# A change to a kernel

A Trainium2 kernel in raw Bass. Each change is traced through the code before it is run; then its result is given, and at the end why.

## The inputs

From the reference program:

~~~python
kernel_name = 'mk_cond_resid_d4_seqx_r4_0da226'
~~~

The reference program's inputs, by name, type and shape:

~~~text
x: float32 [2, 1024, 256]
cond_64: float32 [2, 64]
fside_16xSxS_0: float32 [16, 1024, 1024]
mask_BxS_bf1: bool [2, 1024]
mask_BxS_bk0: bool [2, 1024]
L0_cond_g_norm: float32 [256]
L0_cond_Wq: float32 [256, 1024]
L0_cond_Wkv: float32 [256, 128]
L0_cond_q_scale: float32 [64]
L0_cond_k_scale: float32 [64]
L0_cond_null_attn_bias: float32 [16]
L0_cond_w0: float32 [1, 256]
L0_cond_b0: float32 [256]
L0_cond_g0: float32 [256]
L0_cond_w1: float32 [256, 256]
L0_cond_b1: float32 [256]
L0_cond_g1: float32 [256]
L0_cond_w2: float32 [256, 16]
L0_cond_b2: float32 [16]
L0_cond_Wout: float32 [1024, 256]
L0_cond_g_out: float32 [256]
L1_cond_g_in: float32 [256]
L1_cond_null_attn_bias: float32 [16]
L1_cond_Wq: float32 [256, 1024]
L1_cond_Wkv: float32 [256, 128]
L1_cond_Wo: float32 [1024, 256]
L1_cond_g_out: float32 [256]
L2_cond_wt: float32 [8, 256]
L2_cond_wg: float32 [8, 64]
L2_cond_w_gate: float32 [8, 256, 128]
L2_cond_w_up: float32 [8, 256, 128]
L2_cond_w_down: float32 [8, 128, 256]
L2_cond_sw_gate: float32 [256, 256]
L2_cond_sw_up: float32 [256, 256]
L2_cond_sw_down: float32 [256, 256]
L3_cond_wt: float32 [8, 256]
L3_cond_wg: float32 [8, 64]
L3_cond_w_gate: float32 [8, 256, 128]
L3_cond_w_up: float32 [8, 256, 128]
L3_cond_w_down: float32 [8, 128, 256]
L3_cond_sw_gate: float32 [256, 256]
L3_cond_sw_up: float32 [256, 256]
L3_cond_sw_down: float32 [256, 256]
~~~

## The kernel

This version passes the check below. Parts that the changes do not touch are left out, as marked.

~~~python
import concourse.bass as bass
from concourse import mybir
from contextlib import ExitStack
F32 = mybir.dt.float32
F16 = mybir.dt.float16
I32 = mybir.dt.int32
U8 = mybir.dt.uint8
ALU = mybir.AluOpType
ACT = mybir.ActivationFunctionType
AX = mybir.AxisListType.X
P = 128
B, S, D = 2, 1024, 256
H, DH = 16, 64
INNER = H * DH
TILES = S // P
KC = D // P
HU = 4
HG = H // HU
UNITS = HG * B
STEPS = 2 * TILES
UW = HU * DH
# ... lines 22 to 27 left out
WS = 256.0
# ... lines 29 to 32 left out
class Plan:
    def __init__(self):
        self.steps = STEPS * UNITS * HU
        self.groups = []
        self.first_group = []
        for n in range(self.steps):
            self.first_group.append(len(self.groups))
            nk = self.tile(n) + 1
            first = nk if nk <= 2 else (nk + 1) // 2
            self.groups.append((n, 0, first))
            if first < nk:
                self.groups.append((n, first, nk - first))
        self.first_group.append(len(self.groups))
    def tile(self, n):
        return (n // (UNITS * HU)) % TILES
    def layer(self, n):
        return n // (UNITS * HU * TILES)
    def unit(self, n):
        return n // HU
    def of(self, n):
        return range(self.first_group[n], self.first_group[n + 1])
    def at(self, n):
        return list(self.of(n)) if 0 <= n < self.steps else []
    def groups_done(self, n):
        return self.first_group[n + 1]
def model(nc, a, out):
    plan = Plan()
    N = plan.steps
    ctx = ExitStack()
    with ctx:
        def sb(name, shape, dt=F32):
            return ctx.enter_context(nc.sbuf_tensor(name, shape, dt))
        def pb(name, shape):
            return ctx.enter_context(nc.psum_tensor(name, shape, F32))
        def sem(name):
            return ctx.enter_context(nc.semaphore(name))
        table = nc.dram_tensor("rel_table", (H, TAB), F32).ap()
        x = sb("x", [P, B * TILES, D])
        bias = sb("bias", [P, 2, HU, S])
        moe_w = sb("moe_w", [P, 7680])
        wq = [sb(f"wq{i}", [P, 2, KC, INNER], F16) for i in range(2)]
        wkv = [sb(f"wkv{i}", [P, 2, KC, 2 * DH], F16) for i in range(2)]
        wo = [sb(f"wo{i}", [P, 2, INNER // P, D], F16) for i in range(2)]
        stage = sb("stage", [P, 2, 2048])
        k_a = [sb(f"k_a{i}", [P, B, S], F16) for i in range(2)]
        k_b = [sb(f"k_b{i}", [P, B, S], F16) for i in range(2)]
        v_s = [sb(f"v_s{i}", [P, B * TILES, 2, DH], F16) for i in range(2)]
# ... lines 80 to 86 stand in the diff
        xt = sb("xt", [P, 2, 2, B, KC, P], F16)
        xn = sb("xn", [P, B, D])
        st6 = sb("st6", [P, B, 6])
        mv = sb("mv", [P, B, 2])
        rstd = sb("rstd", [P, B])
        k_d = sb("k_d", [P, B, 2 * DH])
        k_sq = sb("k_sq", [P, B, DH])
        k_ss = sb("k_ss", [P, B])
        k_r = sb("k_r", [P, B])
        biased = sb("biased", [P, 2, S])
        probs = sb("probs", [P, 2, S])
        p_hi = sb("p_hi", [P, 4, 4 * P], F16)
        p_lo = sb("p_lo", [P, 4, 4 * P], F16)
        neg_null = sb("neg_null", [P, 4, HU])
        neg_max = sb("neg_max", [P, 2, HU])
        rows = sb("rows", [P, 2, HU])
        d_null = sb("d_null", [P, HU])
        p_null = sb("p_null", [P, HU])
        denom = sb("denom", [P, HU])
        r_den = sb("r_den", [P, HU])
        o_null = sb("o_null", [P, HU, DH])
        o_raw = sb("o_raw", [P, HU, DH])
        o_n = sb("o_n", [P, HU, DH])
        o_16 = sb("o_16", [P, 2, UW], F16)
        ot = sb("ot", [P, 2, UW // P, P], F16)
        ident16 = sb("ident16", [P, P], F16)
        y_acc = sb("y_acc", [P, B, D])
        y_st = sb("y_st", [P, 6])
        y_mv = sb("y_mv", [P, 2])
        y_rs = sb("y_rs", [P, 1])
        y_s = sb("y_s", [P, D])
        ident = sb("ident", [P, P])
        mhalf = sb("mhalf", [P, 16])
        k_scale = sb("k_scale", [P, DH])
        q_scale = sb("q_scale", [P, DH])
        null_b = [sb(f"null_b{i}", [P, H]) for i in range(2)]
        null_k = sb("null_k", [P, DH])
        null_kd = sb("null_kd", [P, DH])
# ... lines 125 to 130 stand in the diff
        null_r = sb("null_r", [P, 1])
        g_in = [sb(f"g_in{i}", [P, KC]) for i in range(2)]
        g_out = [sb(f"g_out{i}", [P, D]) for i in range(2)]
        mask_words = probs[:, 0, :].bitcast(I32).rearrange("p (l n) -> p l n", l=2)
        mask8 = probs[:, 0, :].bitcast(U8).rearrange("p (l n) -> p l n", l=2)
        ones64 = moe_w[0:G, 6240:6368]
        w1_sb = moe_w[:, 2560:3072].rearrange("p (k n) -> p k n", k=KC)
        w2_sb = moe_w[:, 3072:3104].rearrange("p (k n) -> p k n", k=KC)
        b2_sb = sb("b2_sb", [H, 1])
        rel_i = sb("rel_i", [P, TILES], I32)
        rel_f = sb("rel_f", [P, TILES])
        r_st = sb("r_st", [P, 2, 6])
        r_mv = sb("r_mv", [P, 2, 2])
        r_rs = sb("r_rs", [P, 2])
        rel_v = sb("rel_v", [P, TILES])
        rel_rs = sb("rel_rs", [P, TILES])
        cross = sb("cross", [P, 1])
        g1_c = sb("g1_c", [P, KC])
        g_ws = sb("g_ws", [P, KC])
        g_rows = sb("g_rows", [3 * KC, P])
        rh = moe_w[:, 0:512].rearrange("p (k n) -> p k n", k=2)
        re = moe_w[:, 512:1024].rearrange("p (k n) -> p k n", k=2)
        rht = moe_w[:, 1024:1536].rearrange("p (c k n) -> p c k n", c=KC, k=2)
        rvec = moe_w[:, 3104:4128].rearrange("p (v n) -> p v n", v=4)
        junk = moe_w[:, 4128:4384]
        turned_re = re.rearrange("p c n -> p (c n)").rearrange("p (c n) -> p c n", c=KC)
        tab = moe_w[0:H, 4384:4384 + TAB]
        xr = moe_w[:, 7168:7680].bitcast(F16).rearrange("p (a b c n) -> p a b c n", a=2, b=B, c=KC)
        wt_n = moe_w[0:E, 5536:6048].rearrange("p (l n) -> p l n", l=2)
        wg_n = moe_w[0:E, 6048:6176].rearrange("p (l n) -> p l n", l=2)
        cond_n = moe_w[0:B, 6176:6240]
        wt_s = sb("wt_s", [P, 2, 2, KC, E], F16)
        wt_f = sb("wt_f", [P, 2, KC, E])
        wg_t = sb("wg_t", [G, 2, E])
        cond_t = sb("cond_t", [G, B])
        cond_b = moe_w[0:G, 6368:6624].rearrange("p (b n) -> p b n", b=B)
        lg_half = sb("lg_half", [P, 2, B, E])
        place = sb("place", [P, E])
        mx_hi, mx_lo = (t_[:, :, :].rearrange("p a (k n) -> p a k n", k=KC) for t_ in (k_a[0], k_b[0]))
        gl = [sb(f"gl{i}", [P, CHUNK, E]) for i in range(6)]
        gm = [sb(f"gm{i}", [P, CHUNK]) for i in range(6)]
        comb = sb("comb", [P, 2, CHUNK, E])
        g_t = biased[:, 0, 0:512]
        g_l = biased[:, 1, 0:512]
        h_f = probs[:, :, 0:512]
        h_hi, h_lo = p_hi, p_lo
        moe_h = [moe_w[:, :].bitcast(F16),
                 bias[:, :, :, :].rearrange("p a h n -> p (a h n)")[:, 0:7680].bitcast(F16)]
        def moe_view(layer, hl, off, n):
            base = 2 * off_base[off]
            size = off_size[off]
            return moe_h[layer][:, base + hl * size: base + hl * size + n]
        sizes = {"gate": 2048, "up": 2048, "down": 2048, "sgate": 512, "sup": 512, "sdown": 512}
        off_base, off_size, at = {}, {}, 0
        for name, size in sizes.items():
            off_base[name], off_size[name] = at, size
            at += size
        sc = [pb(f"sc{i}", [P, S]) for i in range(2)]
        tp = [pb(f"tp{i}", [P, 512]) for i in range(2)]
        op = pb("op", [P, 512])
        aux = pb("aux", [P, 512])
# ... lines 192 to 198 stand in the diff
            return sum(queries_by_dma(i) for i in range(u % 2, u + 1, 2))
        def by_dma(u):
            return u // UNITS >= TILES + TILES // 2
        def dma_turns(u):
            return sum(by_dma(i) for i in range(u + 1))
        def pe_turns(u):
            return u + 1 - dma_turns(u)
        def halves_last(u):
            return sum(not halves_first(i) for i in range(u))
        def outputs_read(eng, u):
            if by_dma(u):
                eng.wait_ge(s_turn, 16 * dma_turns(u))
            else:
                eng.wait_ge(s["ot"], pe_turns(u))
        def heads(t, e):
            return t.rearrange("p (c e q) -> p e c q", e=2, q=P)[:, e]
        def null_of(u):
            if u < NU // 2:
                return neg_null[:, u % 4, :]
            T, at_ = divmod(u, UNITS)
            return null_t[:, T % 2, at_ % B, at_ // B * HU:(at_ // B + 1) * HU]
        def free_banks(n):
            return 0 <= n < N - 4 and all(plan.tile(i) < TILES // 2 for i in range(n + 1, n + 4))
        def banks(n):
            if free_banks(n):
                return sc[1][:, 512:1024] if n % HU == 0 else aux, sc[n % 2][:, 512:1024]
            return aux, tp[0] if n < 0 else aux
        def sems(part, names):
            return {name: sem(part + "_" + name) for name in names.split()}
# ... lines 228 to 230 left out
        s = sems("attn", """scores bias biased probs
                    pt p_hi p_lo pv
                    q_proj q_sq q_ss q_nd q_na q_t q_hi q_lo q_dup wnk null_t null
                    q_high q_low x_st x_rs xn xt xt_hi xt_lo xr_hi xr_lo kv kv_act kv_r kv_d kv_v k_dup kt k_hi k_lo
# ... lines 235 to 239 left out
        pool_chain = sem("pool_chain")
# ... lines 241 to 243 left out
        s_queries = [sem(f"queries_turned{i}") for i in range(2)]
# ... lines 245 to 296 left out
        for jn, (loads, *_rest) in enumerate(jobs):
            so_far[jn % 2] += 16 * len(loads)
            stage_value.append(so_far[jn % 2])
        def kv_acts(T):
            return 5 * min(T + 1, TILES) + 3 * max(0, T + 1 - TILES)
        def load_at(jn):
            return 4 * (jn - 3) + 1 + (TILES * HG // 2 if jn >= 6 else 0)
        def y_adds(u):
            T, at_ = divmod(u, UNITS)
            return T * (UNITS - B) + max(0, at_ - B + 1)
        def load_job(eng, jn):
            if jn >= 2:
                eng.wait_ge(job_done, job_end[jn - 2])
            if jn in (3, 6):
                eng.wait_ge(s["wnk"], jn // 3)
            for src, at_, (c, n_) in jobs[jn][0]:
                eng.dma_start(stage[:, jn % 2, at_:at_ + c * n_].rearrange("p (c n) -> p c n", c=c),
                              src).then_inc(s_stage[jn % 2], 16)
        def turn_outputs(eng, u):
            if not by_dma(u):
                return
            eng.wait_ge(s["o_n"], u + 1)
            eng.wait_ge(s["y"], u)
            eng.dma_start_transpose(ot[:, :, :, :].rearrange("p h c q -> p (h c) q"),
                                    o_16[:, :, :].rearrange("p h n -> p (h n)")).then_inc(s_turn, 16)
        def turn_queries(eng, u):
            if not (u < NU and queries_by_dma(u)):
                return
            eng.wait_ge(s["q_low"], query_turns(u))
# ... lines 326 to 332 stand in the diff
            if r == 0:
                eng.wait_ge(setup["pad"], 1)
            eng.wait_ge(setup["tab"], r + 1)
            eng.dma_start(table[:, c0:c0 + w], tab[:, c0:c0 + w]).then_inc(table_in, 16)
        def load_bias(eng, g):
            step, hg = g // HG, g % HG
            layer, t = step // TILES, step % TILES
            w = P * (t + 1)
            if g >= 2:
                eng.wait_ge(s["biased"], UNITS // HG * HU * (g - 1))
            if layer == 0:
                if g % (2 * HG) == 0:
                    eng.wait_ge(table_in, 16 * (g // (2 * HG) + 1))
                src = bass.AP(table.tensor, hg * HU * TAB + (TILES - 1 - t) * P, [[1, P], [TAB, HU], [1, w]])
            else:
                src = a["fside_16xSxS_0"][hg * HU:(hg + 1) * HU, t * P:(t + 1) * P, 0:w]\
                    .rearrange("h p j -> p h j")
            eng.dma_start(bias[:, g % 2, :, 0:w], src).then_inc(s_bias[g % 2], 16)
        HEAD_LOADS = 5
        LATE_LOADS = 3
        NU = N // HU
        U0 = NU // 2
        STEP_N = UNITS * HU
        FIRST, LAST = -20, N + 8
        LINE, ACTIVE, TURN, MIX, SCALE, TURN2, OUT = range(7)
        ROUND = {0: (LINE, 0), 1: (LINE, 1), 6: (ACTIVE, 0), 7: (TURN, 0), 8: (MIX, 0), 11: (MIX, 1),
                 14: (SCALE, 0), 19: (TURN2, 0), 20: (OUT, 0)}
        TANH_AT, ROOT_AT = 2, 12
        IDLE_TURNS = {-7: 4, -5: 8, -4: 2, -3: 2, -2: 2, -1: 2}
# ... lines 362 to 374 left out
        def _(sp):
# ... lines 376 to 378 left out
            for i, pre in ((0, "L2_cond_"), (1, "L3_cond_")):
                sp.dma_start(wt_n[:, i, :], a[pre + "wt"]).then_inc(s_in["moe"], 16)
                sp.dma_start(wg_n[:, i, :], a[pre + "wg"]).then_inc(s_in["moe"], 16)
            sp.dma_start(x_sb[:, :, 0, :], x_in[:, :, 0, :]).then_inc(s_in["x"], 16)
            load_job(sp, 0)
            sp.dma_start(w1_sb[:, :, :], a["L0_cond_w1"].rearrange("(k p) n -> p k n", p=P)).then_inc(s_in["w1"], 16)
            load_job(sp, 1)
            sp.dma_start(w2_sb[:, :, :], a["L0_cond_w2"].rearrange("(k p) n -> p k n", p=P)).then_inc(s_in["w2"], 16)
            sp.dma_start(b2_sb[:, :], a["L0_cond_b2"].rearrange("(h a) -> h a", a=1)).then_inc(s_in["w2"], 16)
            for i, v in enumerate(("mask_BxS_bf1", "mask_BxS_bk0")):
                mk = a[v]
                sp.dma_start(mask_words[DH:P, i, :], bass.AP(mk.tensor, mk.offset, [[0, DH], [1, B * S // 4]]))\
                    .then_inc(s_in["mask"], 16)
            sp.wait_ge(s_stage[1], 16)
            sp.dma_start(g_out[0][:, :], bcast(a["L0_cond_g_out"], D)).then_inc(s_in["late"], 16)
            sp.dma_start(g_out[1][:, :], bcast(a["L1_cond_g_out"], D)).then_inc(s_in["late"], 16)
            sp.dma_start(null_b[1][:, :], bcast(a["L1_cond_null_attn_bias"], H)).then_inc(s_in["late"], 16)
            for b in range(B):
                sp.dma_start(x_sb[:, b, 1:TILES, :], x_in[:, b, 1:TILES, :]).then_inc(s_in["x1"], 16)
            load_job(sp, 2)
            write_table(sp, 0)
            load_bias(sp, 0)
            load_bias(sp, 1)
            n_jobs = 3
            for g in range(2, STEPS * HG):
                if g % HG == 0 and g <= 3 * HG:
                    write_table(sp, g // HG)
                turn_queries(sp, 2 * g - 2)
                turn_outputs(sp, 2 * g - 5)
# ... lines 408 to 414 stand in the diff
            for u in range(2 * STEPS * HG - 5, NU):
                turn_queries(sp, u + 3)
                turn_outputs(sp, u)
            for jn in range(n_jobs + 1, len(jobs)):
                load_job(sp, jn)
            for ch in range(CHUNKS):
                for half in range(2):
                    sp.wait_ge(f["y"], CHUNK * EB * (CHUNKS + ch + 1) - 2 * (1 - half))
                    bt, t0 = divmod(ch * CHUNK + 2 * half, TILES)
                    sp.dma_start(out[bt, t0 * P:(t0 + 2) * P, :].rearrange("(t p) n -> p t n", p=P),
                                 x[:, ch * CHUNK + 2 * half:ch * CHUNK + 2 * half + 2, :]).then_inc(f["out"], 16)
            sp.wait_ge(f["out"], 2 * 16 * CHUNKS)
        @block.gpsimd
        def _(pool):
            gp = nc.gpsimd
            chain = [0]
            def link(ins):
                chain[0] += 1
                ins.then_inc(pool_chain, 1)
                pool.wait_ge(pool_chain, chain[0])
            gp.memset(mhalf[:, :], -0.5).then_inc(setup["mhalf"], 1)
            link(gp.memset(ident[:, :], 0.0))
            gp.affine_select(out=ident[:, :], in_=ident[:, :], compare_op=ALU.not_equal, fill=1.0, base=0,
                             pattern=[[-1, P]], channel_multiplier=1).then_inc(setup["ident"], 1)
            pool.wait_ge(setup["ident"], 1)
            gp.tensor_copy(ident16[:, :], ident[:, :]).then_inc(setup["ident16"], 1)
            link(gp.iota(rel_i[:, :], [[-P, TILES]], base=S - 1, channel_multiplier=-1))
            gp.tensor_copy(rel_f[:, :], rel_i[:, :]).then_inc(setup["rel"], 1)
            gp.memset(ones64[:, :], 1.0).then_inc(setup["ones"], 1)
# ... lines 444 to 457 left out
            def low_half(n):
                jn, hi, lo, at_, w, gain, gc = pieces[n]
                pool.wait_ge(setup["half"], (2, 4 if at_ % INNER < UW else 6, 7 + at_ // 1024)[jn])
                gp.tensor_tensor(lo, stage[:, jn % 2, at_:at_ + w], hi, ALU.subtract).then_inc(job_done, 1)
            def piece(n):
# ... lines 463 to 465 left out
                if gain is None:
                    link(gp.tensor_scalar(src, src, WS, 1.0, ALU.mult, ALU.mult))
                else:
                    link(gp.tensor_scalar(src, src, g_in[gain][:, gc:gc + 1], WS, ALU.mult, ALU.mult))
                link(gp.tensor_copy(hi, src))
                gp.tensor_tensor(lo, src, hi, ALU.subtract).then_inc(job_done, 1)
# ... lines 472 to 476 left out
            def lo_of(en):
                pool.wait_ge(f["h_hi"], en + 1)
                gp.tensor_tensor(h_lo[:, en % 4, :], h_f[:, en % 2, :], h_hi[:, en % 4, :], ALU.subtract)\
                    .then_inc(f["h_lo"], 1)
            def query_copy(u):
                if queries_by_dma(u):
                    pool.wait_ge(s_queries[u % 2], 16 * pair_turns(u))
# ... lines 484 to 493 left out
            for n in range(FIRST, LAST):
# ... lines 495 to 516 left out
                if k == 1 and 1 <= m <= NU:
# ... lines 518 to 524 left out
                    if halves_first(u):
# ... lines 526 to 528 left out
                        last = gp.tensor_tensor(o_16[:, 1, :], o_f, o_16[:, 0, :], ALU.subtract)
                    last.then_inc(s["o_n"], 1)
                if k == 2 and 0 <= m + 3 < U0:
                    u = m + 3
                    pool.wait_ge(s["q_ss"], u + 1)
                    if u >= 1:
                        pool.wait_ge(s["q_nd"], u)
                    link(gp.tensor_tensor(q_r2[:, u % 2, :], q_ss[:, :], mhalf[:, 0:HU], ALU.pow))
                    link(gp.tensor_scalar(q_r2[:, u % 2, :], q_r2[:, u % 2, :], 1e12 / WS, 1.0, ALU.min, ALU.mult))
                    pool.wait_ge(s["q_na"], u + 1)
                    q_h = q_n[:, u % 2, :].rearrange("p (h d) -> p h d", h=HU)
                    gp.tensor_tensor(q_h, q_h, q_r2[:, u % 2, :].unsqueeze(2).to_broadcast([P, HU, DH]), ALU.mult)\
                        .then_inc(s["q_nd"], 1)
# ... lines 542 to 548 left out
                if k == 3 and -2 <= m < 0:
                    pool.wait_ge(s["q_nd"], m + 4)
                    pool.wait_ge(job_done, split[0])
                    query_copy(m + 2)
                if k == 3 and 0 <= m < NU:
                    u = m
                    pool.wait_ge(s["probs"], HU * (u + 1))
                    gp.tensor_tensor(d_null[:, :], neg_max[:, u % 2, :], null_of(u), ALU.subtract)\
# ... lines 557 to 569 left out
                if k == 3 and 0 <= m + 2 < U0:
                    u = m + 2
                    T, at_ = divmod(u, UNITS)
# ... lines 573 to 575 left out
                    gp.tensor_tensor(null_of(u), null_of(u), null_b[0][:, hs], ALU.subtract).then_inc(s["null"], 1)
                for T in range(STEPS):
# ... lines 578 to 582 left out
                    if n == n0 - 11 and T < TILES:
                        pool.wait_ge(s["kv_act"], kv_acts(T))
                        link(gp.tensor_tensor(k_r[:, :], k_ss[:, :], mhalf[:, 0:B], ALU.pow))
                        gp.tensor_scalar(k_r[:, :], k_r[:, :], 1e12 / WS, 1.0, ALU.min, ALU.mult)\
# ... lines 587 to 590 left out
                if k == 0 and 2 <= m <= NU + 1 and (m - 2) % UNITS >= B:
# ... lines 592 to 601 left out
                for p_ in range(STEPS * B):
                    T, bt = divmod(p_, B)
                    mu = T * UNITS + (HG - 1) * B + bt
# ... lines 605 to 620 left out
                if k == 1 and job_end[2] <= split[0] < job_end[9]\
                        and n >= max(2 * STEP_N, 2 * HU * load_at(pieces[split[0]][0])):
# ... lines 623 to 628 left out
                    if split[0] == job_end[8]:
                        pool.wait_ge(s["q_proj"], U0)
# ... lines 631 to 638 left out
        def _(act):
            ac = nc.scalar
# ... lines 641 to 650 left out
            def table_tanh(r):
                act.wait_ge(setup["root"], 1 if r == 0 else 2)
                act.wait_ge(setup["u"], 2 * r + 2)
                for i in range(2):
                    k_ = TILES - 2 - 2 * r + i
                    ac.activation(re[:, i, :], rh[:, i, :], ACT.Tanh, scale=rel_rs[:, k_:k_ + 1])\
                        .then_inc(setup["tanh"], 1)
            def table_turned(r, bank):
                act.wait_ge(setup["pt"], 2 * r + 1)
                ac.activation(rht.rearrange("p c k n -> p (c k n)"), bank, ACT.Copy).then_inc(setup["t"], 1)
            def table_tanh2(r, bank):
# ... lines 662 to 664 left out
                for kc in range(KC):
                    ac.activation(turned_re[:, kc, :], bank[:, kc * 2 * P:(kc + 1) * 2 * P], ACT.Tanh,
                                  scale=g1_c[:, kc:kc + 1]).then_inc(setup["tanh2"], 1)
            halves = [0]
            def weight_half(jn, kc, per, c0, c1):
# ... lines 670 to 672 left out
                ac.activation(src, src, ACT.Copy, scale=g_ws[:, kc:kc + 1]).then_inc(act_chain, 1)
                halves[0] += 1
                act.wait_ge(act_chain, halves[0])
                ac.activation(dst, src, ACT.Copy).then_inc(setup["half"], 1)
            def out_half(c):
                act.wait_ge(s_stage[0], stage_value[2])
                src = stage[:, 0, c * 1024:(c + 1) * 1024]
                ac.activation(src, src, ACT.Copy, scale=WS).then_inc(act_chain, 1)
                halves[0] += 1
                act.wait_ge(act_chain, halves[0])
                ac.activation(flat(wo[0][:, 0])[:, c * 1024:(c + 1) * 1024], src, ACT.Copy).then_inc(setup["half"], 1)
# ... lines 684 to 686 left out
            def x_hi(cn):
                for kc, bank in enumerate(first_banks(cn)):
# ... lines 689 to 691 left out
                    ac.activation(mx_hi[:, cn % 2, kc, :], bank, ACT.Copy).then_inc(f["xt_hi"], 1)
            def gate_exp(cn):
                act.wait_ge(f["shifted"], cn + 1)
                ac.activation(gl[1][:, :, :], gl[0][:, :, :], ACT.Exp).then_inc(f["exp"], 1)
            def tenth(en):
# ... lines 697 to 699 left out
                ac.activation(g_t, sc[en % 2][:, 0:512], ACT.Copy, scale=0.01 / WS).then_inc(f["tenth"], 1)
            def half(en):
# ... lines 702 to 704 left out
                ac.activation(h_hi[:, en % 4, :], h_f[:, en % 2, :], ACT.Copy).then_inc(f["h_hi"], 1)
            for n in range(FIRST, LAST):
# ... lines 707 to 711 left out
                if n == -12:
                    for c0, c1 in ((0, UW), (UW, INNER)):
# ... lines 714 to 720 left out
                first, second = banks(n)
                i = n + 1
                if 0 <= i < N:
                    w = P * (plan.tile(i) + 1)
                    u = plan.unit(i)
                    act.wait_ge(s["biased"], i + 1)
                    if i == 0:
                        act.wait_ge(setup["penalty"], 2)
                    if i >= 2:
                        act.wait_ge(s["pt"], plan.groups_done(i - 2))
                    if i % HU == 0 and u >= 2:
                        act.wait_ge(s["denom"], u - 1)
                    ac.activation(probs[:, i % 2, 0:w], biased[:, i % 2, 0:w], ACT.Exp,
                                  bias=neg_max[:, u % 2, i % HU:i % HU + 1], scale=-1.0,
                                  accum_out=rows[:, u % 2, i % HU:i % HU + 1]).then_inc(s["probs"], 1)
                if k == 0 and 0 <= m - 2 < NU:
                    u = m - 2
                    act.wait_ge(s["y"], u + 1)
                    if u % UNITS < B:
                        if u >= UNITS:
                            act.wait_ge(s["x_new"], (u // UNITS - 1) * B + u % B + 1)
                        dst = y_acc[:, u % B, :]
                    else:
                        if y_adds(u) >= 2:
                            act.wait_ge(s["y_acc"], y_adds(u) - 1)
                        dst = y_s[:, :]
                    ac.activation(dst, first[:, 0:D], ACT.Copy, scale=1.0 / WS).then_inc(s["y_s"], 1)
                if k == 3 and 0 <= m + 2 < NU and not queries_by_dma(m + 2):
                    u = m + 2
                    act.wait_ge(s["q_t"], u + 1)
                    if u >= 2:
                        act.wait_ge(s["scores"], HU * (u - 1))
                    for e in range(2):
# ... lines 754 to 759 stand in the diff
                    if u < U0:
                        if u >= 1:
                            act.wait_ge(s["q_ss"], u)
# ... lines 763 to 775 stand in the diff
                        n0 = T * STEP_N
                        layer, t = divmod(T, TILES)
                        if n == n0 - 15:
                            act.wait_ge(s["xt"], T + 1)
                            if T >= 2:
                                act.wait_ge(s["q_proj"], UNITS * (T - 1))
                            ac.activation(xt[:, T % 2, 0, :, :, :].rearrange("p b c n -> p (b c n)"), second[:, :], ACT.Copy)\
                                .then_inc(s["xt_hi"], 1)
                            if layer == 0:
                                if T >= 1:
                                    act.wait_ge(s["q_proj"], UNITS * T)
                                ac.activation(xr[:, 0, :, :, :].rearrange("p b c n -> p (b c) n"),
                                              turned(second.rearrange("p (c n) -> p c n", n=P)), ACT.Copy)\
                                    .then_inc(s["xr_hi"], 1)
                        if n == n0 - 11:
                            act.wait_ge(s["kv"], T + 1)
                            if T >= 1:
                                act.wait_ge(s["kt"], T)
                            kv_ps = second[:, 0:B * 2 * DH].rearrange("p (b n) -> p b n", b=B)
                            if layer == 0:
                                for bt in range(B):
                                    ac.activation(k_sq[:, bt, :], kv_ps[:, bt, 0:DH], ACT.Square,
                                                  accum_out=k_ss[:, bt:bt + 1]).then_inc(s["kv_act"], 1)
                                    ac.activation(k_d[:, bt, 0:DH], kv_ps[:, bt, 0:DH], ACT.Copy).then_inc(s["kv_act"], 1)
                            else:
                                for i_ in range(2):
                                    ac.activation(k_d[:, :, i_ * DH:(i_ + 1) * DH], kv_ps[:, :, 0:DH], ACT.Copy,
                                                  scale=1.0 / WS).then_inc(s["kv_act"], 1)
                            ac.activation(v_s[layer][:, t::TILES, 0, :], kv_ps[:, :, DH:2 * DH], ACT.Copy, scale=1.0 / WS)\
                                .then_inc(s["kv_act"], 1)
                        if n == n0 - 7:
                            act.wait_ge(s["kt"], T + 1)
                            ac.activation(k_a[layer][:, :, t * P:(t + 1) * P],
                                          second[:, 0:B * P].rearrange("p (b n) -> p b n", b=B), ACT.Copy)\
                                .then_inc(s["k_hi"], 1)
                    if k == 2 and 0 <= m - 1 < NU and not by_dma(m - 1):
                        u = m - 1
                        act.wait_ge(s["ot"], pe_turns(u))
                        if halves_first(u):
                            o_t = second.bitcast(F16)[:, 0:2 * UW].rearrange("p (c q) -> p c q", q=P)
                            ac.activation(ot[:, :, :, :].rearrange("p h c q -> p (h c) q"),
                                          turned(o_t) if u < U0 else o_t, ACT.Copy).then_inc(s["ot_in"], 1)
                        else:
                            o_t = second[:, 0:UW].rearrange("p (c q) -> p c q", q=P)
                            ac.activation(ot[:, 0, :, :], turned(o_t) if u < U0 else o_t, ACT.Copy)\
# ... lines 821 to 829 left out
                for j in range(max(1, len(now))):
                    if j < len(now):
# ... lines 832 to 836 left out
                        ac.activation(p_hi[:, gi % 4, 0:nb * P], tp[gi % 2][:, 0:nb * P], ACT.Copy)\
# ... lines 838 to 840 left out
                if k == 3 and 0 <= m < NU:
# ... lines 842 to 845 left out
                    ac.activation(p_null[:, :], d_null[:, :], ACT.Exp).then_inc(s["p_null"], 1)
# ... lines 847 to 865 left out
        def _(dve):
# ... lines 867 to 872 left out
            def table_vectors():
# ... lines 874 to 881 left out
                for i in range(2):
                    last = ve.tensor_scalar(rvec[:, i, :], rvec[:, i, :], r_mv[:, i, 0:1], 0.5, ALU.subtract, ALU.mult)
# ... lines 884 to 914 left out
            def table_scale(r):
                dve.wait_ge(setup["rstd"], r + 1)
                for i in range(2):
                    last = ve.tensor_scalar(rh[:, i, :], rh[:, i, :], r_mv[:, i, 0:1], r_rs[:, i:i + 1],
                                            ALU.subtract, ALU.mult)
# ... lines 920 to 930 left out
            def row_gains(src):
                dve.wait_ge(setup["gt"], 1)
                ve.tensor_scalar(g_ws[:, :], src[:, 0:KC], WS, None, ALU.mult)
# ... lines 934 to 939 left out
            def x_lo(cn, kc):
                bank = first_banks(cn)[kc]
                dve.wait_ge(f["xt_hi"], KC * cn + kc + 1)
                ve.tensor_tensor(mx_lo[:, cn % 2, kc, :], bank, mx_hi[:, cn % 2, kc, :], ALU.subtract)\
                    .then_inc(f["xt_lo"], 1)
            def over_e(t_):
                return t_[:, :].unsqueeze(2).to_broadcast([P, CHUNK, E])
            def gate_shift(cn):
# ... lines 948 to 950 left out
                link(ve.scalar_tensor_tensor(gl[2][:, :, :], logit_bank(cn).rearrange("p (t e) -> p t e", t=CHUNK),
                                             0.5 / WS, lg_half[:, layer, bt, :].unsqueeze(1).to_broadcast([P, CHUNK, E]),
                                             ALU.mult, ALU.add))
                link(ve.reduce_max(gm[0][:, :], gl[2][:, :, :], AX))
                ve.tensor_tensor(gl[0][:, :, :], gl[2][:, :, :], over_e(gm[0]), ALU.subtract).then_inc(f["shifted"], 1)
# ... lines 956 to 972 left out
            def gate_weights(cn):
                link(ve.scalar_tensor_tensor(gm[4][:, :], gm[2][:, :], 1e-20, gm[3][:, :], ALU.add, ALU.add))
                link(ve.reciprocal(gm[5][:, :], gm[4][:, :]))
                link(ve.tensor_scalar(gl[3][:, :, :], gl[5][:, :, :], 0.0, 1.0 / WS, ALU.is_lt, ALU.mult))
                link(ve.tensor_tensor(gl[3][:, :, :], gl[3][:, :, :], gl[2][:, :, :], ALU.mult))
                ve.tensor_tensor(comb[:, cn % 2, :, :], gl[3][:, :, :], over_e(gm[5]), ALU.mult).then_inc(f["comb"], 1)
            def y_evict(en):
                cn, e = divmod(en, EB)
                ch = cn % CHUNKS
                for i in range(CHUNK):
# ... lines 983 to 989 left out
                    weight = comb[:, cn % 2, i, e:e + 1] if e < E else 1.0 / WS
                    ve.scalar_tensor_tensor(x_t, tp[i // 2][:, (i % 2) * D:(i % 2 + 1) * D], weight, x_t,
                                            ALU.mult, ALU.add).then_inc(f["y"], 1)
            def leaky(en):
                dve.wait_ge(f["tenth"], en + 1)
                ve.scalar_tensor_tensor(g_l, sc[en % 2][:, 0:512], 1.0 / WS, g_t, ALU.mult, ALU.max)\
                    .then_inc(f["leaky"], 1)
            def product(en):
# ... lines 998 to 1000 left out
                ve.scalar_tensor_tensor(h_f[:, en % 2, :], sc[en % 2][:, 512:1024], 1.0 / WS, g_l,
                                        ALU.mult, ALU.mult).then_inc(f["h"], 1)
            def null_columns(l):
                link(ve.tensor_copy(w_nk[l][:, 0, :, :], w_nkf[:, :, :]))
                ve.tensor_tensor(w_nk[l][:, 1, :, :], w_nkf[:, :, :], w_nk[l][:, 0, :, :], ALU.subtract)\
# ... lines 1006 to 1023 left out
            def null_step(j):
                p_, part = divmod(j, 2)
                prod = null_p[:, 0:UW].rearrange("p (h d) -> p h d", h=HU)
                if p_ == KC * HG:
                    null_columns(1)
                elif part == 0:
                    if p_ == 0:
                        dve.wait_ge(job_done, job_end[4])
                    src = stage[:, 0, p_ * UW:(p_ + 1) * UW].rearrange("p (h d) -> p h d", h=HU)
# ... lines 1033 to 1036 left out
            def gate_prep(src):
                dve.wait_ge(setup["mt"], 1)
                link(ve.tensor_scalar(wt_f[:, :, :, :].rearrange("p l k e -> p (l k e)"), src[:, 0:32], WS, None, ALU.mult))
                for l in range(2):
                    link(ve.tensor_copy(wt_s[:, l, 0, :, :], wt_f[:, l, :, :]))
                    ve.tensor_tensor(wt_s[:, l, 1, :, :], wt_f[:, l, :, :], wt_s[:, l, 0, :, :], ALU.subtract)
# ... lines 1043 to 1054 left out
            for n in range(FIRST, LAST):
# ... lines 1056 to 1074 left out
                first, second = banks(n)
                if k == 1 and 1 <= m <= NU:
# ... lines 1077 to 1079 left out
                    ve.tensor_tensor(o_raw[:, :, :], op[:, 0:UW].rearrange("p (h d) -> p h d", h=HU),
# ... lines 1081 to 1084 left out
                if 0 <= i < N:
# ... lines 1086 to 1091 left out
                    if i % HU == 0:
                        if u < U0:
                            dve.wait_ge(s["null"], u + 1)
                        else:
                            dve.wait_ge(s["null_t"], u // UNITS + 1)
# ... lines 1097 to 1101 left out
                        dve.wait_ge(s["bias"], g - TILES * HG + 1)
                    ve.tensor_tensor_reduce(out=biased[:, i % 2, 0:w], in0=sc[i % 2][:, 0:w],
                                            in1=bias[:, g % 2, i % HU, 0:w], scale=-1.0,
                                            scalar=null_of(u)[:, i % HU:i % HU + 1],
                                            op0=ALU.add, op1=ALU.min,
                                            accum_out=neg_max[:, u % 2, i % HU:i % HU + 1]).then_inc(s["biased"], 1)
                for T in range(STEPS):
                    n0 = T * STEP_N
                    layer, t = divmod(T, TILES)
                    tiles = [bt * TILES + t for bt in range(B)]
                    if n == n0 - 17:
                        if layer == 1:
                            dve.wait_ge(s["x_new"], B * (T - TILES + 1))
                        if T == 0:
                            dve.wait_ge(s_in["x"], 16)
                        if T == 1:
                            dve.wait_ge(s_in["x1"], 2 * 16)
                        for bt in range(B):
                            last = ve.bn_stats(st6[:, bt, :], x[:, tiles[bt], :])
                        link(last)
                        for bt in range(B):
                            last = ve.bn_aggr(mv[:, bt, :], st6[:, bt, :])
                        last.then_inc(s["x_st"], 1)
                    if n == n0 - 16:
                        dve.wait_ge(s["x_rs"], T + 1)
                        for bt in range(B):
                            last = ve.tensor_scalar(xn[:, bt, :], x[:, tiles[bt], :], mv[:, bt, 0:1],
                                                    rstd[:, bt:bt + 1], ALU.subtract, ALU.mult)
                        last.then_inc(s["xn"], 1)
# ... lines 1131 to 1139 stand in the diff
                    for e in range(2):
                        ve.tensor_tensor(heads(q_a[DH:P, u % 2, :], e),
                                         first[e * DH:(e + 1) * DH, 0:UW].rearrange("p (c q) -> p c q", q=P),
                                         heads(q_b[0:DH, u % 2, :], e), ALU.subtract).then_inc(s["q_lo"], 1)
                def small():
                    for T in range(STEPS):
                        n0 = T * STEP_N
                        layer, t = divmod(T, TILES)
                        if n == n0 - 15:
                            dve.wait_ge(s["xt_hi"], T + 1)
                            if layer == 0:
                                dve.wait_ge(s["xr_hi"], T + 1)
                            ve.tensor_tensor(xt[:, T % 2, 1, :, :, :].rearrange("p b c n -> p (b c n)"), second[:, :],
                                             xt[:, T % 2, 0, :, :, :].rearrange("p b c n -> p (b c n)"), ALU.subtract)\
                                .then_inc(s["xt_lo"], 1)
                            if layer == 0:
                                ve.tensor_tensor(xr[:, 1, :, :, :].rearrange("p b c n -> p (b c) n"),
                                                 turned(second.rearrange("p (c n) -> p c n", n=P)),
                                                 xr[:, 0, :, :, :].rearrange("p b c n -> p (b c) n"), ALU.subtract)\
                                    .then_inc(s["xr_lo"], 1)
                        if n == n0 - 11:
                            dve.wait_ge(s["kv_act"], kv_acts(T))
                            kv_ps = second[:, 0:B * 2 * DH].rearrange("p (b n) -> p b n", b=B)
                            ve.scalar_tensor_tensor(v_s[layer][:, t::TILES, 1, :], kv_ps[:, :, DH:2 * DH], 1.0 / WS,
                                                    v_s[layer][:, t::TILES, 0, :], ALU.mult, ALU.subtract)\
                                .then_inc(s["kv_v"], 1)
                        if n == n0 - 7:
                            dve.wait_ge(s["k_hi"], T + 1)
                            cols = slice(t * P, (t + 1) * P)
                            ve.tensor_tensor(k_b[layer][0:DH, :, cols],
                                             second[0:DH, 0:B * P].rearrange("p (b n) -> p b n", b=B),
                                             k_a[layer][0:DH, :, cols], ALU.subtract).then_inc(s["k_lo"], 1)
                            nl_ps = second[:, B * P:B * P + B * H].rearrange("p (b h) -> p b h", b=B)
                            if layer == 0:
                                if T >= 2:
                                    dve.wait_ge(s["null"], UNITS * (T - 1))
                                ve.tensor_scalar(null_t[:, T % 2, :, :], nl_ps, -1.0, None, ALU.mult)\
                                    .then_inc(s["null_t"], 1)
                            else:
                                dve.wait_ge(s["d_null"], UNITS * (T - 1))
                                if t == 0:
                                    dve.wait_ge(s_in["late"], 16 * LATE_LOADS)
                                ve.scalar_tensor_tensor(null_t[:, T % 2, :, :], nl_ps, -DH ** -0.5 / WS,
                                                        null_b[1][:, :].unsqueeze(1).to_broadcast([P, B, H]),
                                                        ALU.mult, ALU.subtract).then_inc(s["null_t"], 1)
                    if k == 2 and 0 <= m - 1 < NU and not halves_first(m - 1):
                        u = m - 1
                        dve.wait_ge(s["ot_hi"], halves_last(u) + 1)
                        o_t = second[:, 0:UW].rearrange("p (c q) -> p c q", q=P)
                        ve.tensor_tensor(ot[:, 1, :, :], turned(o_t) if u < U0 else o_t, ot[:, 0, :, :], ALU.subtract)\
# ... lines 1190 to 1198 left out
                for j in range(max(1, len(now))):
                    if j < len(now):
# ... lines 1201 to 1203 left out
                        ve.tensor_tensor(p_lo[:, gi % 4, 0:nb * P], tp[gi % 2][:, 0:nb * P],
                                         p_hi[:, gi % 4, 0:nb * P], ALU.subtract).then_inc(s["p_lo"], 1)
# ... lines 1206 to 1224 left out
                if (k == 1 and 0 <= m + 3 < U0 and n != -3) or n == -2:
                    u = m + 3
                    dve.wait_ge(s["q_sq"], u + 1)
                    if u >= 1:
                        dve.wait_ge(s["q_nd"], u)
# ... lines 1230 to 1252 left out
                for p_ in range(STEPS * B):
                    T, bt = divmod(p_, B)
                    mu = T * UNITS + (HG - 1) * B + bt
# ... lines 1256 to 1259 left out
                    if n == HU * (mu + 2) + 2:
                        dve.wait_ge(s["y_rs"], p_ + 1)
                        ve.tensor_scalar(y_acc[:, bt, :], y_acc[:, bt, :], y_mv[:, 0:1], y_rs[:, 0:1],
                                         ALU.subtract, ALU.mult).then_inc(s["y_n"], 1)
# ... lines 1264 to 1289 left out
        def _(pe):
            te = nc.tensor
            def three(out_, l_hi, l_lo, r_hi, r_lo, first, last):
                te.matmul(out_, l_hi, r_hi, start=first, stop=False)
# ... lines 1294 to 1348 left out
            def pv(gi):
# ... lines 1350 to 1358 left out
                if gi == plan.first_group[n] and plan.unit(n) % UNITS == 0 and h == 0:
                    pe.wait_ge(s["kv_v"], plan.unit(n) // UNITS + 1)
# ... lines 1361 to 1445 left out
            for n in range(FIRST, LAST):
# ... lines 1447 to 1456 left out
                first, second = banks(n)
                i = n + 3
                if 0 <= i < N:
# ... lines 1460 to 1465 left out
                    if h == 0:
                        pe.wait_ge(s["q_dup"], u + 1)
                        if not queries_by_dma(u):
                            pe.wait_ge(s["q_lo"], 2 * (u + 1))
                        if u % UNITS == 0:
                            pe.wait_ge(s["k_lo"], u // UNITS + 1)
# ... lines 1472 to 1485 left out
                if k == 0 and 0 <= m - 2 < NU:
                    u = m - 2
                    layer, hg = u // U0, (u % UNITS) // B
# ... lines 1489 to 1493 left out
                    if u % U0 == 0:
                        pe.wait_ge(job_done, job_end[3 * layer + 2])
                    for cc in range(UW // P):
                        rows_ = hg * (UW // P) + cc
                        last = three(first[:, 0:D], ot[:, 0, cc, :], ot[:, 1, cc, :],
                                     wo[layer][:, 0, rows_, :], wo[layer][:, 1, rows_, :],
                                     cc == 0, cc == UW // P - 1)
                    last.then_inc(s["y"], 1)
                if k == 3 and 0 <= m + 2 < NU and not queries_by_dma(m + 2):
# ... lines 1503 to 1505 left out
                    if u < U0:
                        pe.wait_ge(s["q_nd"], u + 1)
                    for c in range(UW // P):
                        last = te.transpose(first[:, c * P:(c + 1) * P], q_n[:, u % 2, c * P:(c + 1) * P], ident[:, :])
                    last.then_inc(s["q_t"], 1)
                if k == 1 and 0 <= m + 3 < NU:
                    u = m + 3
                    layer = u // U0
                    T, hg, bt = u // UNITS, (u % UNITS) // B, u % B
                    if u < U0:
                        take(False, (s["q_na"], u + 1), (s["q_sq"], u + 1))
                    else:
                        take(False, (s["q_high"], query_turns(u)), (s["q_low"], query_turns(u)))
# ... lines 1519 to 1526 left out
                    for kc in range(KC):
                        cols = slice(hg * UW, (hg + 1) * UW)
                        x_q = xr if layer == 0 else xt[:, T % 2]
                        last = three(first[:, 0:UW], x_q[:, 0, bt, kc, :], x_q[:, 1, bt, kc, :],
# ... lines 1531 to 1533 left out
                def small():
# ... lines 1535 to 1573 left out
                    if k == 2 and 0 <= m - 1 < NU and not by_dma(m - 1):
# ... lines 1575 to 1580 left out
                        o_t = second.bitcast(F16)
                        for cc in range(UW // P):
                            cols = slice(cc * P, (cc + 1) * P)
                            if halves_first(u):
                                for hl in range(2):
                                    at_ = (hl * (UW // P) + cc) * P
# ... lines 1587 to 1659 left out
~~~

## The check

Each version is built for the chip and then run in the instruction-level simulator with its race detector on. The run must end, and the outputs must be finite and agree with the reference within bounds. A version can fail by a data race, a semaphore race, a deadlock, NaN or inf, wrong values, a read of memory that it has not written, or a refusal by the build. The simulator fills memory that was never written with NaN and refuses most reads of bytes that still belong to an earlier tile. The race detector takes semaphore waits and drains, with what follows from them, as order. Queue order serves between TensorE's matmuls and transposes, except in the row-tile case below; on another engine it does not order a compute instruction's write after an earlier compute instruction's read, whatever the distance. It also counts as data races, when nothing orders them, two engines on one PSUM bank and 32-partition quadrant, reads included; two matmuls from different row tiles of one tiling mode into one bank and quadrant; and two Pool instructions in which different Q7 cores both read or both write the same 16 partitions, the cores being counted from each operand's start partition. A wait on an engine's compute instruction covers its earlier compute instructions. Most reads of SBUF or PSUM bytes last written under another tensor's name are refused, padding included.

## Change 1, to the kernel above

~~~diff
--- before.py
+++ after.py
@@ -80,7 +80,6 @@
         q_a = sb("q_a", [P, 2, HU * P], F16)
         q_b = sb("q_b", [P, 2, HU * P], F16)
         q_n = sb("q_n", [P, 2, UW])
-        q_16 = q_n[:, :, :].bitcast(F16).rearrange("p a (h e d) -> p a h e d", h=HU, e=2)
         q_sq = sb("q_sq", [P, HU, DH])
         q_ss = sb("q_ss", [P, HU])
         q_r2 = sb("q_r", [P, 2, HU])
@@ -125,6 +124,8 @@
         w_nk = [sb(f"w_nk{i}", [P, 2, KC, H], F16) for i in range(2)]
         w_nkf = sb("w_nkf", [P, KC, H])
         null_p = moe_w[:, 1536:1536 + INNER]
+        q_16 = [t_.bitcast(F16).rearrange("p (a h e d) -> p a h e d", a=2, h=HU, e=2)
+                for t_ in (moe_w[:, 0:512], q_n[:, :, :].rearrange("p a n -> p (a n)"))]
         null_t = sb("null_t", [P, 2, B, H])
         null_v = sb("null_v", [P, DH])
         null_sq = sb("null_sq", [P, DH])
@@ -192,7 +193,10 @@
         def halves_first(u):
             return u // UNITS % TILES >= TILES // 2
         def queries_by_dma(u):
-            return u >= U0
+            return u >= UNITS * TILES // 2
+        def query_halves(u):
+            pair = q_16[u // U0]
+            return pair[:, u % 2, :, :, :]
         def query_turns(u):
             return sum(queries_by_dma(i) for i in range(u + 1))
         def pair_turns(u):
@@ -326,7 +330,7 @@
             if u >= 2:
                 eng.wait_ge(s["scores"], HU * (u - 1))
             eng.dma_start_transpose(q_a[:, u % 2, :].rearrange("p (h q) -> p h q", q=P),
-                                    q_16[:, u % 2, :, :, :].rearrange("p h e d -> p (h e d)")).then_inc(s_queries[u % 2], 16)
+                                    query_halves(u).rearrange("p h e d -> p (h e d)")).then_inc(s_queries[u % 2], 16)
         def write_table(eng, r):
             c0 = (TILES - 2 - 2 * r) * P
             w = 2 * P if r else TAB - c0
@@ -408,7 +412,7 @@
                 turn_queries(sp, 2 * g - 1)
                 turn_outputs(sp, 2 * g - 4)
                 load_bias(sp, g)
-                if n_jobs < 10 and g == load_at(n_jobs) + 1:
+                if n_jobs < 10 and g == load_at(n_jobs) + (4 if n_jobs == 5 else 1):
                     load_job(sp, n_jobs)
                     n_jobs += 1
             load_job(sp, n_jobs)
@@ -754,6 +758,13 @@
                         ac.activation(heads(q_b[0:DH, u % 2, :], e),
                                       first[e * DH:(e + 1) * DH, 0:UW].rearrange("p (c q) -> p c q", q=P), ACT.Copy)\
                             .then_inc(s["q_hi"], 1)
+                if k == 0 and 0 <= m + 2 < U0 and queries_by_dma(m + 2):
+                    u = m + 2
+                    act.wait_ge(s["q_nd"], u + 1)
+                    if query_turns(u - 2) > 0:
+                        act.wait_ge(s_queries[u % 2], 16 * pair_turns(u - 2))
+                    ac.activation(query_halves(u)[:, :, 0, :], q_n[:, u % 2, :].rearrange("p (h d) -> p h d", h=HU),
+                                  ACT.Copy).then_inc(s["q_high"], 1)
                 if k == 1 and 0 <= m + 3 < NU:
                     u = m + 3
                     act.wait_ge(s["q_proj"], u + 1)
@@ -763,13 +774,13 @@
                         ac.activation(q_sq[:, :, :].rearrange("p h d -> p (h d)"), first[:, 0:UW], ACT.Square)\
                             .then_inc(s["q_sq"], 1)
                     if u < U0:
+                        if query_turns(u - 2) > 0:
+                            act.wait_ge(s["q_low"], query_turns(u - 2))
                         ac.activation(q_n[:, u % 2, :], first[:, 0:UW], ACT.Copy).then_inc(s["q_na"], 1)
                     else:
-                        if query_turns(u - 2) > 0:
-                            act.wait_ge(s_queries[u % 2], 16 * pair_turns(u - 2))
-                        else:
-                            act.wait_ge(s["q_t"], u - 1)
-                        ac.activation(q_16[:, u % 2, :, 0, :], first[:, 0:UW].rearrange("p (h d) -> p h d", h=HU),
+                        act.wait_ge(s_queries[u % 2], 16 * pair_turns(u - 2))
+                        act.wait_ge(s["q_low"], query_turns(u - 2))
+                        ac.activation(query_halves(u)[:, :, 0, :], first[:, 0:UW].rearrange("p (h d) -> p h d", h=HU),
                                       ACT.Copy, scale=DH ** -0.5 / WS).then_inc(s["q_high"], 1)
                 def small():
                     for T in range(STEPS):
@@ -1131,9 +1142,14 @@
                 if k == 1 and U0 <= m + 3 < NU:
                     u = m + 3
                     dve.wait_ge(s["q_high"], query_turns(u))
-                    ve.scalar_tensor_tensor(q_16[:, u % 2, :, 1, :], first[:, 0:UW].rearrange("p (h d) -> p h d", h=HU),
-                                            DH ** -0.5 / WS, q_16[:, u % 2, :, 0, :], ALU.mult, ALU.subtract)\
+                    ve.scalar_tensor_tensor(query_halves(u)[:, :, 1, :], first[:, 0:UW].rearrange("p (h d) -> p h d", h=HU),
+                                            DH ** -0.5 / WS, query_halves(u)[:, :, 0, :], ALU.mult, ALU.subtract)\
                         .then_inc(s["q_low"], 1)
+                if k == 0 and 0 <= m + 2 < U0 and queries_by_dma(m + 2):
+                    u = m + 2
+                    dve.wait_ge(s["q_high"], query_turns(u))
+                    ve.tensor_tensor(query_halves(u)[:, :, 1, :], q_n[:, u % 2, :].rearrange("p (h d) -> p h d", h=HU),
+                                     query_halves(u)[:, :, 0, :], ALU.subtract).then_inc(s["q_low"], 1)
                 if k == 3 and 0 <= m + 2 < NU and not queries_by_dma(m + 2):
                     u = m + 2
                     dve.wait_ge(s["q_hi"], 2 * (u + 1))
~~~

### Trace

**Step 1, the hunks.**
- q_16 changes from one F16 view of `q_n` to a list: entry 0 is `moe_w[:, 0:512]`, entry 1 is `q_n`.
- `queries_by_dma(u)` changes its threshold from U0 to `UNITS * TILES // 2`. `query_halves(u)` picks entry u // U0 and slot u % 2.
- `turn_queries` reads `query_halves(u)`.
- SP loads job 5 at g = load_at(5) + 4.
- ACT gains a k == 0 block for layer 0: it waits `q_nd` and `s_queries`, writes the high halves and increments `q_high`.
- ACT's `q_n` write gains a `q_low` wait. The layer 1 branch loses its `q_t` wait and gains `q_low`.
- DVE's layer 1 low halves use the new name, and a k == 0 block writes layer 0 low halves and increments `q_low`.

**Step 2, numbers.** UNITS = 8, STEPS = 16, N = 512, NU = 128, U0 = 64, STEP_N = 32. Queries go by DMA from u = 32, so layer 0 units 32 to 63 change path. The left-out definitions of m and k fit n = 4m + k.

**Step 3, shapes.** `moe_w[:, 0:512]` is 512 words, or 1024 F16, equal to 2·4·2·64. Slot 0 is words 0 to 255 and slot 1 is words 256 to 511. The `q_n` entry has the same size. Per head, (e d) is 128 columns, so the transpose puts high halves on partitions 0 to 63 and low halves on 64 to 127, matching `q_a`'s use. The dtype is two bytes, the destination is SBUF and the issuer is SP: the Trainium skill's DMA page allows this. Output and query transposes both come from SP, one stream. The new ACT and DVE operands are all SBUF, starting at partition 0. Nothing is illegal here.

**Step 4, counters.** `q_high` in layer 0: u = 32 runs at m = 30, k = 0 (n = 120) and reaches 1; u = 63 runs at n = 244 and reaches 32; u = 64 runs at m = 61, k = 1 (n = 245) and reaches 33. Both ACT and DVE keep unit order. `query_turns(32)` = 1 and `query_turns(63)` = 32 agree. For u = 32 and 33, `query_turns(u - 2)` is 0, so the guard skips. For u = 34, `pair_turns(32)` = 1, so ACT waits for 16 on `s_queries[0]`, the full count.

**Step 5, `q_n` reuse.** Can ACT overwrite `q_n` of u - 2 while DVE still reads it? For u = 34, `act.wait_ge(s["q_low"], query_turns(u - 2))` waits for 1, which is unit 32's low half. It also covers the high half, since DVE waited for it. For u = 64, `q_low` ≥ `query_turns(62)` = 31 protects slot 0 of `q_n` from unit 62's readers. For u = 66 the pair wait covers the DMA read. The removed `q_t` wait concerned units 62 and 63, which no longer use PE. These accesses are ordered.

**Step 6, SP and deadlock.** turn_queries(32) stands at g = 17, after `load_bias(sp, 16)`. It needs `q_low` 1 (n = 120) and `scores` 4·31 = 124, reached by PE near n = 120. Bias 17 is first used at n = 136. No cycle. Job 5 now loads at g = 13 after bias 13, which waits `biased` 96. Could Pool block on its stage too early? Pieces start at n ≥ 64; the number of pieces in jobs 3 and 4 is left out. No cycle can be shown.

**Step 7, older users of words 0 to 511.** `rh` is `moe_w[:, 0:512]`, used in table rounds. SP's last `write_table` is r = 3 at g = 12 and waits for `setup["tab"]` 4. The first new write is at n = 120 and follows `q_nd` 33, long after those rounds. `null_p` starts at word 1536 and `xr` at word 7168. No overlap there.

**Step 8, later users of those words.** `moe_h[0]` is `moe_w[:, :].bitcast(F16)`, and `off_base["gate"]` is 0 with size 2048. The gate high half covers F16 0 to 2047, words 0 to 1023, and so contains both query slots. When are gate weights written?

wo of layer 1 waits for `job_end[3 * layer + 2]` = job_end[5], so jobs 3 to 5 are layer 1 attention weights. Jobs from 6 are then MoE weights. A stage holds 2048 words, exactly one of gate, up or down. The sdown region, words 7168 to 7679, is `xr`, and the wait `if split[0] == job_end[8]: pool.wait_ge(s["q_proj"], U0)` guards the first piece of job 9. This fits gate, up and down as jobs 6, 7 and 8, with the shared weights in job 9. The `jobs` list itself is left out.

**Step 9, timing of job 6.** load_at(6) = 4·3 + 1 + 16 = 29. SP loads it at g = 30 after bias 30, which waits `biased` 232. Pool takes pieces once n ≥ 2·4·29 = 232, at k == 1, hence n = 233, m = 58. The `q_proj` wait for U0 comes only with job 9.

Layer 0 queries are not over then. Unit 60's halves are written at n = 232 and unit 63's at n = 244. SP issues turn_queries(60) at g = 31, after job 6's load. It reads slot 0, words 0 to 255.

**Step 10, is anything ordering them?** Pool's printed waits in `piece` and the split block do not name `s_queries` for unit 60 before job 6. `query_copy` waits for such transposes, but its unit 60 turn belongs near unit 60's scores; the exact line is left out. Even a copy placed early cannot protect units 61 to 63: Pool's own `q_nd` for unit 61 is at k == 2, m = 58 (n = 234), after the first piece. ACT then writes unit 61's halves into words 256 to 511 and unit 62's into words 0 to 255. Gate weights and query halves therefore share bytes in time. Pool's hi copy meets SP's transpose read of unit 60, and later pieces meet ACT and DVE writes. If undetected, the layer 0 gate weights would hold query values: finite and wrong.

**Step 11, weighing.** Counters, `q_n` reuse and the transpose form hold. The new home of layer 0 halves overlaps the MoE gate region, whose filling starts about n = 233 while queries use it to n = 244. The first failure forecast is an unordered access on `moe_w[:, 0:512]`; wrong values rank behind it. The doubt is the unseen job order and the lines around the split.

Verdict before the run: it fails with a data race (chance of passing: 34 in 100).

### Result

The version failed with a data race.

~~~text
RaceCondition: Single-core race (core 0)
WRITE(moe_w) without proper synchronization with prior op READ(moe_w) that updates queries_turned0 to 240, but this WRITE only waited on queries_turned0 >= 224. The prior op is SDMA packets on HWDGE queue of SP (qSPDynamicHW) engines 0,1,2,3,4,5,6,7,8,9,10,11,12,13,14,15 (#86 on engine 0).
Prior Instruction I-242 :  SP DmaTransposeAnt wait:S[attn_scores]>=236 out=[dt.float16@q_a_set:[[1024, 128], [128, 4], [1, 128]]] in=[dt.float16@moe_w_set:[[15360, 128], [1, 512]]] tile_src_rows=16 tile_src_cols=128  update:S[queries_turned0]+=16
Current Instruction I-2874 :  PL TensorCopy wait:S[pool_chain]>=322 out=[dt.float16@moe_w_set:[[15360, 128], [1, 256]]] in=[dt.float32@stage_set:[[4096, 128], [1, 256]]]  update:S[pool_chain]++1
~~~

## Trying a fix

Step 10 found it. I-242 is unit 60's transpose: its wait 236 is 4·59 and its 240 is 16·15. I-2874, Pool's gate copy, had waited only for 224, unit 58. The halves need words whose MoE pieces start after unit 63's turn.

~~~diff
--- before.py
+++ after.py
@@ -126,5 +126,5 @@
         null_p = moe_w[:, 1536:1536 + INNER]
         q_16 = [t_.bitcast(F16).rearrange("p (a h e d) -> p a h e d", a=2, h=HU, e=2)
-                for t_ in (moe_w[:, 0:512], q_n[:, :, :].rearrange("p a n -> p (a n)"))]
+                for t_ in (moe_w[:, 2560:3072], q_n[:, :, :].rearrange("p a n -> p (a n)"))]
         null_t = sb("null_t", [P, 2, B, H])
         null_v = sb("null_v", [P, DH])
~~~

Words 2560 to 3071 held `w1_sb`, whose table rounds end long before n = 120. They lie in the up region, likely job 7, which starts at n >= 2·4·33 = 264. Pool's `query_copy` turns for units 62 and 63 likely fall near n = 243 and 247, so their `s_queries` waits come first. Sizes and counters stay. The risks are the unseen job order, the copy's place, and a later fault hidden by this one. Chance of passing: 84 in 100.

The patched version passed the check.

The run confirms that the halves at words 2560 to 3071 pass the check, though not on a chip. The patch takes the halves out of the gate words, adds no wait and keeps the whole change. The halves still share words with the up weights, so there the order in time has to keep them apart. The job order and the place of `query_copy` were guessed at from left-out lines; the pass fits them without showing them. Another place to mend is Pool's `n >=` threshold for job 6, together with a wait for the last layer 0 turns.

## Why change 1 failed

The rule is in the message: a compute engine's write over bytes that an earlier SP DMA reads needs a wait that covers that read's completion. Before the change, `q_16` lay in `q_n`, outside `moe_w`, so gate pieces never met a query half.

A chip would be harmed. ACT's unit 62 write to slot 0 waits for `q_nd` 63, which Pool issues after that first gate piece, so gate weights are overwritten (not run).

The trace in hindsight. Steps 8 to 10 decided it, and they hold. Recounted, one detail in step 6 is wrong: 136 is the row index i at which bias 17 is first needed, not the loop n. ACT, with `i = n + 1`, already waits for `biased` 137 at n = 135. The slip does not change that step's conclusion about SP. The order of the jobs and Pool's place for `query_copy(60)` rested on left-out lines. The message settles both as far as needed: the copy from `stage` writes words of `moe_w` that unit 60's transpose reads, which are gate words, and Pool had not yet waited for unit 60's turn. Step 10's overwrite of weights by later query halves was a second fault. The patched version does not have it in the gate range. In the up range it is absent if up is job 7, whose pieces start at n >= 264, after unit 63's halves are written at n = 244; the `jobs` list is left out and the run passed.

To carry over. When a buffer moves into a scratch region that later receives weights, compute which weight range covers those words, and see that waits order the first fill after the last read, a DMA's included, as well as after the last write.
